# Completion tracking of the routed-row scatters in the combine phase, over its three row buffers

A Trainium2 kernel in raw Bass, reviewed for correctness before it was run.

## The reference

~~~python
import numpy as np
import jax
import jax.numpy as jnp
def _softmax(x, axis=-1):
    return jax.nn.softmax(x, axis=axis)
def _gelu(x):
    return jax.nn.gelu(x, approximate=True)
def _silu(x):
    return jax.nn.silu(x)
def _sigmoid(x):
    return jax.nn.sigmoid(x)
def _layernorm(x, axis=-1, eps=1e-05):
    m = jnp.mean(x, axis=axis, keepdims=True)
    v = jnp.var(x, axis=axis, keepdims=True)
    return (x - m) / jnp.sqrt(v + eps)
def _scatter_add(tgt, idx, src, axis=0):
    return tgt.at[idx].add(src)
def _segment_sum(src, seg, n):
    return jax.ops.segment_sum(src, seg, n)
kernel_name = 'mk_lm_tower_d2_tok_ids768_r4_55d991'
def setup_inputs(seed: int=0):
    np.random.seed(seed)
    _w = jnp.asarray
    def _rec_inputs():
        import jax
        import jax.numpy as jnp
        _rk = jax.random.key(seed)
        x = jax.random.randint(jax.random.fold_in(_rk, 1), (32, 128), 0, 30522, jnp.int32)
        mask_BS_i1_0 = jnp.where(jnp.ones((32, 128), dtype=bool), 1, 0).astype(jnp.int32)
        return (x, mask_BS_i1_0)
    x, mask_BS_i1_0 = _rec_inputs()
    def _L0_tok_setup():
        import jax, jax.numpy as jnp
        import numpy as np
        VOCAB = 30522
        HIDDEN = 192
        MAX_POS = 128
        TYPE_VOCAB = 2
        EPS = 1e-05
        key = jax.random.key(seed)
        k1, k2, k3, k4, k5 = jax.random.split(key, 5)
        B, S = (32, 128)
        return {'input_ids': jax.random.randint(k1, (B, S), 0, VOCAB, dtype=jnp.int64 if jax.config.jax_enable_x64 else jnp.int32), 'token_type_ids': jax.random.randint(k2, (B, S), 0, TYPE_VOCAB, dtype=jnp.int32), 'tok_w': jax.random.normal(k3, (VOCAB, HIDDEN), dtype=jnp.float32), 'pos_w': jax.random.normal(k4, (MAX_POS, HIDDEN), dtype=jnp.float32), 'type_w': jax.random.normal(k5, (TYPE_VOCAB, HIDDEN), dtype=jnp.float32), 'gamma': jnp.ones((HIDDEN,), dtype=jnp.float32), 'beta': jnp.zeros((HIDDEN,), dtype=jnp.float32)}
    _L0_tok_all = _L0_tok_setup()
    _L0_tok_in = {k: v for k, v in _L0_tok_all.items() if k in ('tok_w', 'pos_w', 'type_w', 'gamma', 'beta')}
    del _L0_tok_all
    def _L0_attn_setup():
        import jax, jax.numpy as jnp
        import numpy as np
        B, S, D, H = (8, 512, 192, 192)
        key = jax.random.key(seed)
        kx, kq, kk, kv = jax.random.split(key, 4)
        scale = 1.0 / np.sqrt(D)
        return {'x': jax.random.normal(kx, (B, S, D), dtype=jnp.float32), 'Wq': jax.random.normal(kq, (D, H), dtype=jnp.float32) * scale, 'Wk': jax.random.normal(kk, (D, H), dtype=jnp.float32) * scale, 'Wv': jax.random.normal(kv, (D, H), dtype=jnp.float32) * scale}
    _L0_attn_all = _L0_attn_setup()
    _L0_attn_in = {k: v for k, v in _L0_attn_all.items() if k in ('Wq', 'Wk', 'Wv')}
    del _L0_attn_all
    def _L0_ffn_setup():
        import jax, jax.numpy as jnp
        import numpy as np
        EPS_NORM = 1e-06
        EPS_LN = 1e-05
        def _layernorm(x, g, b):
            mu = jnp.mean(x, axis=-1, keepdims=True)
            var = jnp.mean(jnp.square(x - mu), axis=-1, keepdims=True)
            return (x - mu) * jax.lax.rsqrt(var + EPS_LN) * g + b
        key = jax.random.key(seed)
        ks = jax.random.split(key, 6)
        b, m, d = (8, 256, 192)
        n, p = (64, 16)
        h = 2 * d
        x = jax.random.normal(ks[0], (b, m, d), dtype=jnp.float32)
        phi = jax.random.normal(ks[1], (n, p, d), dtype=jnp.float32)
        ln_g = jnp.ones((n, d), dtype=jnp.float32)
        ln_b = jnp.zeros((n, d), dtype=jnp.float32)
        w1 = jax.random.normal(ks[2], (n, d, h), dtype=jnp.float32) * (1.0 / np.sqrt(d))
        b1 = jax.random.normal(ks[3], (n, h), dtype=jnp.float32) * 0.01
        w2 = jax.random.normal(ks[4], (n, h, d), dtype=jnp.float32) * (1.0 / np.sqrt(h))
        b2 = jax.random.normal(ks[5], (n, d), dtype=jnp.float32) * 0.01
        return {'x': x, 'phi': phi, 'ln_g': ln_g, 'ln_b': ln_b, 'w1': w1, 'b1': b1, 'w2': w2, 'b2': b2}
    _L0_ffn_all = _L0_ffn_setup()
    _L0_ffn_in = {k: v for k, v in _L0_ffn_all.items() if k in ('phi', 'ln_g', 'ln_b', 'w1', 'b1', 'w2', 'b2')}
    del _L0_ffn_all
    def _L1_attn_setup():
        import jax, jax.numpy as jnp
        import numpy as np
        HEADS = 12
        ROPE_THETA = 10000.0
        def _rope(t):
            B, H, N, D = t.shape
            inv_freq = 1.0 / ROPE_THETA ** (jnp.arange(0, D, 2, dtype=jnp.float32) / D)
            freqs = jnp.arange(N, dtype=jnp.float32)[:, None] * inv_freq[None, :]
            freqs = jnp.repeat(freqs, 2, axis=-1)
            cos, sin = (jnp.cos(freqs), jnp.sin(freqs))
            tp = t.reshape(B, H, N, D // 2, 2)
            rot = jnp.stack([-tp[..., 1], tp[..., 0]], axis=-1).reshape(B, H, N, D)
            return t * cos + rot * sin
        key = jax.random.key(seed)
        k1, k2, k3 = jax.random.split(key, 3)
        dim = 192
        x = jax.random.normal(k1, (2, 512, dim), dtype=jnp.float32)
        w_qkv = jax.random.normal(k2, (3 * dim, dim), dtype=jnp.float32) * dim ** (-0.5)
        w_proj = jax.random.normal(k3, (dim, dim), dtype=jnp.float32) * dim ** (-0.5)
        b_proj = jnp.zeros((dim,), dtype=jnp.float32)
        return {'x': x, 'w_qkv': w_qkv, 'w_proj': w_proj, 'b_proj': b_proj}
    _L1_attn_all = _L1_attn_setup()
    _L1_attn_in = {k: v for k, v in _L1_attn_all.items() if k in ('w_qkv', 'w_proj', 'b_proj')}
    del _L1_attn_all
    def _L1_ffn_setup():
        import jax, jax.numpy as jnp
        import numpy as np
        import math
        SQRT_2_OVER_PI = math.sqrt(2.0 / math.pi)
        def gelu(x):
            return x * 0.5 * (1.0 + jnp.tanh(SQRT_2_OVER_PI * (x + 0.044715 * x * x * x)))
        key = jax.random.key(seed)
        ks = jax.random.split(key, 6)
        B, S, D, M, E = (8, 128, 192, 768, 8)
        return {'x': jax.random.normal(ks[0], (B, S, D), dtype=jnp.float32), 'router_w': jax.random.normal(ks[1], (D, E), dtype=jnp.float32) * (1.0 / np.sqrt(D)), 'w1': jax.random.normal(ks[2], (E, D, M), dtype=jnp.float32) * (1.0 / np.sqrt(D)), 'b1': jax.random.normal(ks[3], (E, M), dtype=jnp.float32) * 1e-06, 'w2': jax.random.normal(ks[4], (E, M, D), dtype=jnp.float32) * (1.0 / np.sqrt(M)), 'b2': jax.random.normal(ks[5], (E, D), dtype=jnp.float32) * 1e-06}
    _L1_ffn_all = _L1_ffn_setup()
    _L1_ffn_in = {k: v for k, v in _L1_ffn_all.items() if k in ('router_w', 'w1', 'b1', 'w2', 'b2')}
    del _L1_ffn_all
    return {'x': x, 'mask_BS_i1_0': mask_BS_i1_0, 'L0_tok_tok_w': _L0_tok_in['tok_w'], 'L0_tok_pos_w': _L0_tok_in['pos_w'], 'L0_tok_type_w': _L0_tok_in['type_w'], 'L0_tok_gamma': _L0_tok_in['gamma'], 'L0_tok_beta': _L0_tok_in['beta'], 'L0_attn_Wq': _L0_attn_in['Wq'], 'L0_attn_Wk': _L0_attn_in['Wk'], 'L0_attn_Wv': _L0_attn_in['Wv'], 'L0_ffn_phi': _L0_ffn_in['phi'], 'L0_ffn_ln_g': _L0_ffn_in['ln_g'], 'L0_ffn_ln_b': _L0_ffn_in['ln_b'], 'L0_ffn_w1': _L0_ffn_in['w1'], 'L0_ffn_b1': _L0_ffn_in['b1'], 'L0_ffn_w2': _L0_ffn_in['w2'], 'L0_ffn_b2': _L0_ffn_in['b2'], 'L1_attn_w_qkv': _L1_attn_in['w_qkv'], 'L1_attn_w_proj': _L1_attn_in['w_proj'], 'L1_attn_b_proj': _L1_attn_in['b_proj'], 'L1_ffn_router_w': _L1_ffn_in['router_w'], 'L1_ffn_w1': _L1_ffn_in['w1'], 'L1_ffn_b1': _L1_ffn_in['b1'], 'L1_ffn_w2': _L1_ffn_in['w2'], 'L1_ffn_b2': _L1_ffn_in['b2']}
def reference(x, mask_BS_i1_0, L0_tok_tok_w, L0_tok_pos_w, L0_tok_type_w, L0_tok_gamma, L0_tok_beta, L0_attn_Wq, L0_attn_Wk, L0_attn_Wv, L0_ffn_phi, L0_ffn_ln_g, L0_ffn_ln_b, L0_ffn_w1, L0_ffn_b1, L0_ffn_w2, L0_ffn_b2, L1_attn_w_qkv, L1_attn_w_proj, L1_attn_b_proj, L1_ffn_router_w, L1_ffn_w1, L1_ffn_b1, L1_ffn_w2, L1_ffn_b2):
    import jax
    import jax.numpy as jnp
    def _L0_tok_ref(input_ids, token_type_ids, tok_w, pos_w, type_w, gamma, beta):
        import jax, jax.numpy as jnp
        import numpy as np
        VOCAB = 30522
        HIDDEN = 192
        MAX_POS = 128
        TYPE_VOCAB = 2
        EPS = 1e-05
        S = input_ids.shape[-1]
        emb = tok_w[input_ids] + pos_w[jnp.arange(S)] + type_w[token_type_ids]
        mean = jnp.mean(emb, axis=-1, keepdims=True)
        var = jnp.mean(jnp.square(emb - mean), axis=-1, keepdims=True)
        out = (emb - mean) * gamma * jax.lax.rsqrt(var + EPS) + beta
        return out
    def _L0_attn_ref(x, Wq, Wk, Wv):
        import jax, jax.numpy as jnp
        import numpy as np
        B, S, D, H = (8, 512, 192, 192)
        q = jnp.einsum('bsd,dh->bsh', x, Wq)
        k = jnp.einsum('bsd,dh->bsh', x, Wk)
        v = jnp.einsum('bsd,dh->bsh', x, Wv)
        S_len = x.shape[-2]
        scores = jnp.einsum('bqh,bkh->bqk', q, k)
        tril = jnp.tril(jnp.ones((S_len, S_len), dtype=jnp.float32))
        scores = jnp.where(tril == 0, -jnp.inf, scores)
        attn = jax.nn.softmax(scores, axis=-1)
        return jnp.einsum('bqk,bkh->bqh', attn, v)
    def _L0_ffn_ref(x, phi, ln_g, ln_b, w1, b1, w2, b2):
        import jax, jax.numpy as jnp
        import numpy as np
        EPS_NORM = 1e-06
        EPS_LN = 1e-05
        def _layernorm(x, g, b):
            mu = jnp.mean(x, axis=-1, keepdims=True)
            var = jnp.mean(jnp.square(x - mu), axis=-1, keepdims=True)
            return (x - mu) * jax.lax.rsqrt(var + EPS_LN) * g + b
        phi_n = phi * jax.lax.rsqrt(jnp.sum(jnp.square(phi), axis=0, keepdims=True) + EPS_NORM)
        bsz, m, d = x.shape
        n, p, _ = phi_n.shape
        logits = jnp.einsum('bmd,npd->bmnp', x, phi_n)
        D = jax.nn.softmax(logits, axis=1)
        C = jax.nn.softmax(logits.reshape(bsz, m, n * p), axis=-1)
        Xs = jnp.einsum('bmd,bmnp->bnpd', x, D)
        hdn = _layernorm(Xs, ln_g[:, None, :], ln_b[:, None, :])
        hdn = jnp.einsum('bnpd,ndh->bnph', hdn, w1) + b1[:, None, :]
        hdn = jax.nn.gelu(hdn, approximate=False)
        Ys = jnp.einsum('bnph,nhd->bnpd', hdn, w2) + b2[:, None, :]
        Ys = Ys.reshape(bsz, n * p, d)
        Y = jnp.einsum('bsd,bms->bmd', Ys, C)
        return Y
    def _L1_attn_ref(x, w_qkv, w_proj, b_proj):
        import jax, jax.numpy as jnp
        import numpy as np
        HEADS = 12
        ROPE_THETA = 10000.0
        def _rope(t):
            B, H, N, D = t.shape
            inv_freq = 1.0 / ROPE_THETA ** (jnp.arange(0, D, 2, dtype=jnp.float32) / D)
            freqs = jnp.arange(N, dtype=jnp.float32)[:, None] * inv_freq[None, :]
            freqs = jnp.repeat(freqs, 2, axis=-1)
            cos, sin = (jnp.cos(freqs), jnp.sin(freqs))
            tp = t.reshape(B, H, N, D // 2, 2)
            rot = jnp.stack([-tp[..., 1], tp[..., 0]], axis=-1).reshape(B, H, N, D)
            return t * cos + rot * sin
        B, N, C = x.shape
        H = HEADS
        d = C // H
        scale = d ** (-0.5)
        qkv = x @ w_qkv.T
        q, k, v = jnp.split(qkv, 3, axis=-1)
        def to_heads(t):
            return t.reshape(B, N, H, d).transpose(0, 2, 1, 3)
        q, k, v = map(to_heads, (q, k, v))
        q = _rope(q * scale)
        k = _rope(k)
        attn = jnp.einsum('bhid,bhjd->bhij', q, k)
        attn = jax.nn.softmax(attn, axis=-1)
        out = jnp.einsum('bhij,bhjd->bhid', attn, v)
        out = out.transpose(0, 2, 1, 3).reshape(B, N, C)
        return out @ w_proj.T + b_proj
    def _L1_ffn_ref(x, router_w, w1, b1, w2, b2):
        import jax, jax.numpy as jnp
        import numpy as np
        import math
        SQRT_2_OVER_PI = math.sqrt(2.0 / math.pi)
        def gelu(x):
            return x * 0.5 * (1.0 + jnp.tanh(SQRT_2_OVER_PI * (x + 0.044715 * x * x * x)))
        B, S, D = x.shape
        E = router_w.shape[1]
        T = B * S
        C = T // E
        xf = x.reshape(T, D)
        router_logits = xf @ router_w
        router_probs = jax.nn.softmax(router_logits, axis=-1)
        expert_gate = jnp.max(router_probs, axis=-1)
        expert_index = jnp.argmax(router_probs, axis=-1)
        expert_mask = jax.nn.one_hot(expert_index, E, dtype=xf.dtype)
        position_in_expert = (jnp.cumsum(expert_mask, axis=0) * expert_mask).astype(jnp.int32)
        expert_mask = expert_mask * (position_in_expert < C).astype(xf.dtype)
        expert_mask_flat = jnp.sum(expert_mask, axis=-1)
        expert_gate = expert_gate * expert_mask_flat
        combine = (expert_gate * expert_mask_flat)[:, None, None] * jax.nn.one_hot(expert_index, E, dtype=xf.dtype)[:, :, None] * jax.nn.one_hot(position_in_expert, C, dtype=xf.dtype)
        dispatch = (combine != 0).astype(xf.dtype)
        expert_inputs = jnp.einsum('td,tec->ecd', xf, dispatch)
        h = gelu(jnp.einsum('ecd,edm->ecm', expert_inputs, w1) + b1[:, None, :])
        expert_outputs = gelu(jnp.einsum('ecm,emd->ecd', h, w2) + b2[:, None, :])
        out = jnp.einsum('ecd,tec->td', expert_outputs, combine)
        return out.reshape(B, S, D)
    h = _L0_tok_ref(x, mask_BS_i1_0, L0_tok_tok_w, L0_tok_pos_w, L0_tok_type_w, L0_tok_gamma, L0_tok_beta)
    h = h + _L0_attn_ref(_layernorm(h, axis=-1), L0_attn_Wq, L0_attn_Wk, L0_attn_Wv)
    h = h + _L0_ffn_ref(_layernorm(h, axis=-1), L0_ffn_phi, L0_ffn_ln_g, L0_ffn_ln_b, L0_ffn_w1, L0_ffn_b1, L0_ffn_w2, L0_ffn_b2)
    h = h + _L1_attn_ref(_layernorm(h, axis=-1), L1_attn_w_qkv, L1_attn_w_proj, L1_attn_b_proj)
    h = h + _L1_ffn_ref(_layernorm(h, axis=-1), L1_ffn_router_w, L1_ffn_w1, L1_ffn_b1, L1_ffn_w2, L1_ffn_b2)
    return h
_drawn_inputs = setup_inputs
def setup_inputs(seed=0):
    import zlib
    import numpy as np
    out = dict(_drawn_inputs(seed))
    spreads = {'L0_tok_gamma': (1.0, 0.2),
     'L0_tok_beta': (0.0, 0.1),
     'L0_ffn_ln_g': (1.0, 0.6),
     'L0_ffn_ln_b': (0.0, 0.777),
     'L1_attn_b_proj': (0.0, 0.1)}
    factors = {'L0_ffn_b1': 42.037, 'L0_ffn_b2': 33.677, 'L1_ffn_b1': 64.0, 'L1_ffn_b2': 64.0}
    for name, (base, spread) in spreads.items():
        noise = np.random.default_rng([zlib.crc32(name.encode()), seed]).standard_normal(out[name].shape)
        drawn = base * np.exp(spread * noise) if base else spread * noise
        out[name] = jnp.asarray(drawn.astype(out[name].dtype))
    for name, factor in factors.items():
        out[name] = (out[name] * factor).astype(out[name].dtype)
    return out
~~~

## The kernel before

This version failed with a semaphore race:

~~~text
SemaphoreRace: DVE (I-11253) waits for semaphore $136 scattered >= 32, which can be met by Pool (I-6080) (incremented it to 16), Pool (I-6083) (incremented it to 32) and also by Pool (I-6093) (incremented it to 48), Pool (I-6096) (incremented it to 64): on hardware the wait may pass after either.
~~~

Parts that the change does not touch are left out, as marked.

~~~python
from contextlib import ExitStack
import concourse.bass as bass
from concourse import mybir
import numpy as np
F32 = mybir.dt.float32
F32R = mybir.dt.float32r
I32 = mybir.dt.int32
ALU = mybir.AluOpType
ACT = mybir.ActivationFunctionType
AX_X = mybir.AxisListType.X
ds = bass.ds
P = 128
NB = 32
D = 192
DR = D - P
GB = 4
NG = NB // GB
NE0 = 64
SP_E = 16
NS = NE0 * SP_E
NC = NS // P
H0 = 384
NH = 12
HD = D // NH
NE1 = 8
H1 = 768
CAP = P * NB // NE1
TAG = 2
EPS = 1e-5
EPS_PHI = 1e-6
MASKED = -1e30
# ... lines 32 to 56 left out
class Alloc:
    def __init__(self, nc, ctx):
        self.nc, self.ctx, self.sems = nc, ctx, []
    def sb(self, name, shape, dt=F32):
        return self.ctx.enter_context(self.nc.sbuf_tensor(name, shape, dt))
    def sem(self, name):
        self.sems.append(self.nc.alloc_semaphore(name))
# ... lines 64 to 67 left out
def tower_program(nc, ins, out):
    with ExitStack() as ctx:
        al = Alloc(nc, ctx)
        T = {}
        T["ident"] = al.sb("ident", [P, P])
        T["h"] = al.sb("h_all", [P, NB, D])
        T["half"] = al.sb("minus_half", [P, GB])
        T["minus_upper"] = al.sb("minus_upper", [P, 1])
        T["bank"] = ctx.enter_context(nc.psum_tensor("bank", [P, 8, 512], F32))
        T["xs"] = nc.dram_tensor("slot_sums", [NS, NB, 1 + D], F32, kind="Internal").ap()
        T["lg"] = nc.dram_tensor("slot_logits", [NB, P, NC, P], F32, kind="Internal").ap()
        T["nm_rows"] = nc.dram_tensor("token_neg_max_rows", [NB, P], F32, kind="Internal").ap()
        T["nm"] = al.sb("token_neg_max", [P, NB])
        T["ys"] = nc.dram_tensor("slot_outputs", [NS, NB, D], F32, kind="Internal").ap()
        T["xm"] = nc.dram_tensor("routed_inputs", [NE1 * CAP, TAG + D], F32, kind="Internal").ap()
        with ExitStack() as c1:
            with ExitStack() as c2:
# ... lines 85 to 89 left out
                for n, shape in (("M0", [P, D]), ("M1", [DR, D]), ("Wv0", [P, D]), ("Wv1", [DR, D]),
                                 ("causal", [P, P]), ("pos0", [P, D]), ("dtype", [P, D]),
                                 ("maskf", [P, NB]), ("gamma", [P, D]), ("beta", [P, D]),
                                 ("phiT0", [P, NS]), ("phiT1", [P, NS])):
                    T[n] = a2.sb(n, shape)
                T["ids"] = a2.sb("ids", [P, NB], I32)
                T["phi_norm"], T["xm_filled"] = a2.sb("phi_norm", [P, 2, SP_E]), a2.sem("routed_rows_filled")
                T["zero"] = a2.sb("zero", [P, 4, TAG + D])
# ... lines 98 to 104 left out
def tower_phase(nc, ins, T):
    with ExitStack() as ctx:
# ... lines 107 to 109 left out
        ids, zero = T["ids"], T["zero"]
        maski, type0, type1 = sb("maski", [P, NB], I32), sb("type0", [P, D]), sb("type1", [P, D])
        WqT0, WqT1 = sb("WqT0", [P, D]), sb("WqT1", [DR, D])
        WkT0, WkT1 = sb("WkT0", [P, D]), sb("WkT1", [DR, D])
# ... lines 114 to 154 left out
        U = bank[:, 2:4, 0:2 * (D + 1)].rearrange("p k (j d) -> p k j d", j=2)
# ... lines 156 to 175 left out
        with nc.Block() as block:
# ... lines 177 to 256 left out
            def _(dve):
# ... lines 258 to 396 left out
                st.link(dve.memset(zero[:], 0.0))
                dve.memset(zero[:, :, 1:2], float(NB * P)).then_inc(zeroed, 1)
                dve.wait_ge(tables_in, 6 * 16)
                st.did(dve.tensor_tensor(T["pos0"][:], T["pos0"][:], type0[:], ALU.add))
# ... lines 401 to 616 left out
def expert_phase(nc, T, name, n_exp, hid, src, dst, w1, b1T, w2, b2, act_fn, ln=None, routed_to=None):
    MT = hid // P
# ... lines 619 to 621 left out
    with ExitStack() as ctx:
# ... lines 623 to 676 left out
        with nc.Block() as block:
# ... lines 678 to 736 left out
            if routed:
                @block.gpsimd
                def _(pool):
                    def turn(i):
                        for u in range(2):
                            n = i * 2 + u
                            wait_apart(pool, gated, n + 1)
                            for j in range(4):
                                pool.indirect_dma_start(
                                    out=routed_to,
                                    out_offset=bass.IndirectOffsetOnAxis(ap=numbers[u][:, j, :], axis=0),
                                    in_=ysum[u][:, j, :], in_offset=None, bounds_check=NB * P - 1,
                                    oob_is_err=False, compute_op=ALU.add).then_inc(stored[u], 16)
                    each_pair(pool, turn)
                    for u in range(2):
# ... lines 752 to 903 left out
                    dve.tensor_copy(numbers[u][:], tags[u][:, :, 1:2])
                    dve.wait_ge(act_steps, n + 1)
                    dve.tensor_tensor(ysum[u][:], stage[u][:], tags[u][:, :, 0:1].broadcast_to([P, 4, D]),
                                      ALU.mult).then_inc(gated, 1)
                if ln is not None:
                    slot_stats(0, 0)
                    slot_stats(1, 1)
                    slot_norm(0, 0)
                    slot_norm(1, 1)
                    slot_stats(2, 0)
                split_x(0, 0)
                w1_lo(0, 0)
                if ln is not None:
                    slot_norm(2, 0)
                each_pair(dve, turn)
                if routed:
                    gate(n_exp - 1, 1, turns - 1)
def combine_phase(nc, ins, T, out):
    with ExitStack() as ctx:
        al = Alloc(nc, ctx)
        sb, sem = al.sb, al.sem
        bank, ident, h, half = T["bank"], T["ident"], T["h"], T["half"]
        lg = [sb(f"slot_logits{u}", [P, NC, P]) for u in range(2)]
        nmb = [sb(f"token_neg_max_rows{u}", [P, P]) for u in range(2)]
        ysb = [sb(f"slot_out_and_one{u}", [P, NC, D + 1]) for u in range(2)]
        cT, cinv = sb("combineT", [P, NC, P]), sb("row_inv", [P, 1])
        st6, mv = sb("ln45_stats", [P, 2, 6]), sb("ln45_mean_var", [P, 2, 2])
        ve, rs = sb("ln45_var_eps", [P, 2]), sb("ln45_rstd", [P, 2])
        x4 = sb("x4", [P, D + DR])
        x4hi, x4lo, x4both = sb("x4T_hi", [P, 2 * P], F32R), sb("x4T_lo", [P, P], F32R), sb("x4T_hi_over_lo", [P, P], F32R)
        Wraw = sb("Wqkv", [P, 2, 3 * D])
        Whi, Wlo = sb("Wqkv_hi", [P, 2, 3 * D], F32R), sb("Wqkv_lo", [P, 2, 3 * D], F32R)
        Wp0, Wp1 = sb("Wproj0", [P, D]), sb("Wproj1", [DR + 1, D])
        cos, sin = sb("rope_cos", [P, 2 * D]), sb("rope_sin", [P, 2 * D])
        straight, crossed = sb("rope_straight", [P, 2 * D]), sb("rope_crossed", [P, 2 * D])
        qk = sb("qk_padded", [P, 2 * NH, 2 * HD])
        vs = [sb(f"v_and_one{u}", [P, NH, HD + 1]) for u in range(2)]
        kqT = sb("headsT_kq", [P, 2, 3 * P])
        nmx = sb("head_neg_max", [P, 4, 3])
        pr = sb("probs", [P, 4, 3, P])
        pT = sb("probsT1", [P, 4, 3, P])
        oinv, o = sb("head_inv", [P, NH]), sb("attn_out", [P, D])
        oT0, oT1 = sb("oT0", [P, P]), sb("oT1", [DR + 1, P])
        x5 = [sb(f"x5_rows{k}", [P, 2, TAG + D]) for k in range(3)]
        x5T = sb("x5T", [P, 2, 2, P])
        rw0, rw1 = sb("router0", [P, NE1]), sb("router1", [P, NE1])
        rank, numbers = sb("rank", [P, NE1]), sb("token_numbers", [P, NB])
        upto, ones = sb("upto", [P, P]), sb("ones", [P, P])
        limit, so_far = sb("expert_limit", [P, NE1]), sb("counted_so_far", [P, 2, NE1])
        nlm, lx = sb("router_neg_max", [P, 2]), sb("router_less_max", [P, 2, NE1])
        lex, lsum = sb("router_exp", [P, 2, NE1]), sb("router_sum", [P, 2])
        ranked, first = sb("ranked", [P, 2, NE1]), sb("first", [P, 2])
        onehot, over = sb("onehot", [P, 2, NE1]), sb("over_limit", [P, 2, NE1])
        rows8, row_f = sb("row_by_expert", [P, 2, NE1]), sb("row_of_token", [P, 2])
        to_i = [sb(f"to_i{k}", [P, 2], I32) for k in range(3)]
        W_in, tables_in, router_in = sem("qkv_weights_in"), sem("attn1_tables_in"), sem("router_in")
        lg_in, ys_in = [sem(f"slot_logits_in{u}") for u in range(2)], [sem(f"slot_out_in{u}") for u in range(2)]
        out_stored, scattered, steps = sem("out_stored"), sem("scattered"), sem("combine_vector_steps")
        S = {n: sem(n) for n in (
            "ones_set", "padded", "pool_tables", "vector_tables", "W_hi_ready", "W_split", "C_ready", "C_exp", "Y_done",
            "h2_ready", "ln_var", "ln_rstd", "x4_ready", "x4T_done", "x4_hi_ready", "x4_split",
            "qk_done", "v_done", "v_took", "rope_ready", "qkT_done", "qk_took",
            "S_done", "head_max", "S_exp", "pT_done", "pT_took", "g_done", "o_ready", "oT_done",
            "oT_took", "p_done", "h3_ready", "x5_ready", "x5T_done", "x5T_took", "router_done", "logits_read",
            "router_exped", "chosen", "counted", "counts_read", "placed", "numbered")}
        heads = bank[:, 3, D:D + NH * (HD + 1)].rearrange("p (a d) -> p a d", d=HD + 1)
        x4T = bank[:, 0, 2 * P:4 * P]
        projected = bank[:, 1, 0:D]
        by_expert = bank[:, 7, 0:2 * NE1].rearrange("p (j e) -> p j e", e=NE1)
        NPAIR = NB // 2
        def each_turn(turn):
            def batch(b):
                return b if 0 <= b < NB else None
            def pair(first_turn, t):
                k, odd = divmod(t - first_turn, 2)
                return k if odd == 0 and 0 <= k < NPAIR else None
            for t in range(NB + 6):
                turn(t, t % 2, batch(t + 1), batch(t), batch(t - 1), batch(t - 2), batch(t - 3),
                     pair(5, t), pair(6, t), pair(7, t))
        def bank7_free(eng, a, r, z):
            eng.wait_ge(S["S_exp"], 4 * (NB if a is None else a + 1))
            past(eng, S["counts_read"], r if r is not None else z)
            past(eng, S["logits_read"], r if r is not None else z + 1)
        with nc.Block() as block:
            @block.sync
            def _(sp):
                def load_logits(b):
                    past(sp, S["C_exp"], b - 1)
                    sp.dma_start(lg[b % 2][:], T["lg"][b]).then_inc(lg_in[b % 2], 16)
                    sp.dma_start(nmb[b % 2][:], T["nm_rows"][b, :].partition_broadcast(P)).then_inc(lg_in[b % 2], 16)
                def load_outputs(b):
                    past(sp, S["Y_done"], b - 1)
                    sp.dma_start(ysb[b % 2][:, :, 0:D], T["ys"][:, b, :].rearrange("(c p) d -> p c d", p=P)
                                 ).then_inc(ys_in[b % 2], 16)
                load_logits(0)
                load_outputs(0)
                load_logits(1)
                for t, s in ((Wp0, ins["Wproj"][0:P]), (Wp1, ins["Wproj"][P:D + 1])):
                    sp.dma_start(t[:], s).then_inc(tables_in, 16)
                def turn(t, u, n, y, q, a, p, r, z, w):
                    if t + 1 < NB:
                        load_outputs(t + 1)
                    if t + 2 < NB:
                        load_logits(t + 2)
                    if 0 <= t - 4 < NB:
                        sp.wait_ge(S["h3_ready"], t - 3)
                        sp.dma_start(out[(t - 4) * P:(t - 3) * P, :], h[:, t - 4, :]).then_inc(out_stored, 16)
                each_turn(turn)
                sp.wait_ge(out_stored, 16 * NB)
            @block.gpsimd
            def _(pool):
                for u in range(2):
                    pool.memset(ysb[u][:, :, D:], 1.0).then_inc(S["ones_set"], 1)
                pool.memset(qk[:], 0.0).then_inc(S["padded"], 1)
                for u in range(2):
                    pool.memset(vs[u][:], 1.0).then_inc(S["ones_set"], 1)
                def rsqrt(t, y, p):
                    c = slice(0 if y is not None else 1, 2 if p is not None else 1)
                    pool.wait_ge(S["ln_var"], t + 1)
                    pool.tensor_tensor(rs[:, c], ve[:, c], half[:, c], ALU.pow).then_inc(S["ln_rstd"], 1)
                def turn(t, u, n, y, q, a, p, r, z, w):
                    if w is not None:
                        pool.wait_ge(S["placed"], w + 1)
                        pool.wait_ge(S["numbered"], w + 1)
                        for j in range(2):
                            pool.indirect_dma_start(
                                out=T["xm"], out_offset=bass.IndirectOffsetOnAxis(ap=to_i[w % 3][:, j:j + 1], axis=0),
                                in_=x5[w % 3][:, j, :], in_offset=None, bounds_check=NE1 * CAP - 1,
                                oob_is_err=False).then_inc(scattered, 16)
                    if y is not None or p is not None:
                        rsqrt(t, y, p)
                    if t == 1:
                        pool.memset(upto[:], 1.0).then_inc(S["pool_tables"], 1)
                        pool.memset(ones[:], 1.0).then_inc(S["pool_tables"], 1)
                        pool.wait_ge(S["pool_tables"], 2)
                        pool.affine_select(out=upto[:], in_=upto[:], compare_op=ALU.is_ge, fill=0.0, base=0,
                                           pattern=[[1, P]], channel_multiplier=-1).then_inc(S["pool_tables"], 1)
                    if z is not None:
                        if z == 0:
                            pool.wait_ge(router_in, 64)
                        past(pool, scattered, 32 * (z - 2))
                        pool.tensor_copy(x5[z % 3][:, :, 1:2], numbers[:, 2 * z:2 * z + 2].unsqueeze(2)
                                         ).then_inc(S["numbered"], 1)
                each_turn(turn)
                pool.wait_ge(scattered, 16 * NB)
            @block.tensor
            def _(pe):
                def turn(t, u, n, y, q, a, p, r, z, w):
                    if q is not None:
                        if q == 0:
                            pe.wait_ge(S["W_split"], 1)
                        pe.wait_ge(S["x4_split"], q + 1)
                        past(pe, S["qk_took"], q)
                        past(pe, S["o_ready"], q - 1)
                        for o_, c, done in ((bank[:, 2, 0:2 * D], slice(0, 2 * D), "qk_done"),
                                            (bank[:, 3, 0:D], slice(2 * D, 3 * D), "v_done")):
                            matmuls(pe, o_, [
                                (x4hi[:, 0:P], Whi[:, 0, c]), (x4hi[:, 0:P], Wlo[:, 0, c]), (x4lo[:], Whi[:, 0, c]),
                                (x4both[:], Whi[:, 1, c]), (x4both[:], Wlo[:, 1, c])]).then_inc(S[done], 1)
                    if p is not None:
                        if p == 0:
                            pe.wait_ge(tables_in, 64)
                        pe.wait_ge(S["oT_took"], 2 * p + 2)
                        matmuls(pe, projected, [(oT0[:], Wp0[:]), (oT1[:], Wp1[:])]).then_inc(S["p_done"], 1)
                    if y is not None:
                        if y == 0:
                            pe.wait_ge(S["ones_set"], 5)
                        pe.wait_ge(ys_in[u], 16 * (y // 2 + 1))
                        pe.wait_ge(S["C_exp"], y + 1)
                        past(pe, S["h2_ready"], y)
                        past(pe, S["x4_split"], y)
                        for c in range(NC):
                            last = pe.matmul(bank[:, 0, 0:D + 1], cT[:, c, :], ysb[u][:, c, :],
                                             start=c == 0, stop=c == NC - 1)
                        last.then_inc(S["Y_done"], 1)
                    if r is not None:
                        bank7_free(pe, a, r, z)
                        pe.wait_ge(S["x5_ready"], 2 * r + 2)
                        for j in range(2):
                            for k in range(2):
                                last = pe.transpose(bank[:, 7, (2 * j + k) * P:(2 * j + k + 1) * P],
                                                    x5[r % 3][:, j, TAG + k * DR:TAG + k * DR + P], ident[:])
                        last.then_inc(S["x5T_done"], 1)
                    if z is not None:
                        bank7_free(pe, a, r, z)
                        if z == 0:
                            pe.wait_ge(S["pool_tables"], 3)
                        pe.wait_ge(S["chosen"], z + 1)
                        matmuls(pe, bank[:, 7, 0:2 * NE1], [
                            (upto[:], onehot[:].rearrange("p j e -> p (j e)")),
                            (ones[:], so_far[:].rearrange("p j e -> p (j e)"))]).then_inc(S["counted"], 1)
                    if a is not None:
                        pe.wait_ge(S["S_exp"], 4 * a + 4)
                        for k in range(3):
                            for m in range(4):
                                s, g = divmod(k * 4 + m, 3)
                                last = pe.transpose(bank[:, 4 + k, m * P:(m + 1) * P], pr[:, s, g, :], ident[:])
                            last.then_inc(S["pT_done"], 1)
                    if q is not None:
                        pe.wait_ge(S["rope_ready"], q + 1)
                        past(pe, S["h3_ready"], q - 1)
                        for k in (1, 0):
# ... lines 1106 to 1120 left out
                    if a is not None:
                        pe.wait_ge(S["v_took"], min(a + 2, NB))
                        for k in range(3):
                            pe.wait_ge(S["pT_took"], 3 * a + k + 1)
# ... lines 1125 to 1184 left out
                        past(act, S["router_done"], r)
                        act.activation(x5T[:].rearrange("p j k t -> p (j k t)"), bank[:, 7, :], ACT.Copy
                                       ).then_inc(S["x5T_took"], 1)
                    if z is not None:
                        act.wait_ge(S["logits_read"], z + 1)
                        act.activation(lex[:], lx[:], ACT.Exp).then_inc(S["router_exped"], 1)
                    if a is not None:
                        for k in range(3):
                            act.wait_ge(S["pT_done"], 3 * a + k + 1)
                            past(act, S["g_done"], a)
                            act.activation(pT[:].rearrange("p s g n -> p (s g n)")[:, k * 512:(k + 1) * 512],
                                           bank[:, 4 + k, :], ACT.Copy).then_inc(S["pT_took"], 1)
                    if q is not None:
                        act.wait_ge(S["qkT_done"], q + 1)
                        past(act, S["S_done"], 4 * q)
                        act.activation(kqT[:], bank[:, 1:3, 0:3 * P], ACT.Copy).then_inc(S["qk_took"], 1)
                    if n is not None:
                        exp_combine(n)
                    if y is not None:
                        act.wait_ge(S["x4T_done"], y + 1)
                        past(act, S["v_done"], y)
                        act.activation(x4hi[:], x4T, ACT.Copy).then_inc(S["x4_hi_ready"], 1)
                for k, rows in ((0, slice(0, P)), (1, slice(0, DR)), (1, slice(DR, P))):
                    act.dma_start(Wraw[rows, k, :], ins["Wqkv"][0:P] if k == 0 else ins["Wqkv"][P:D]).then_inc(W_in, 16)
                act.dma_start(cos[:], ins["cos"]).then_inc(tables_in, 16)
                act.dma_start(sin[:], ins["sin"]).then_inc(tables_in, 16)
                act.dma_start(rw0[:], ins["router"][0:P]).then_inc(router_in, 16)
                act.dma_start(rw1[DR:P, :], ins["router"][P:D]).then_inc(router_in, 16)
                act.dma_start(rank[:], ins["rank"].partition_broadcast(P)).then_inc(router_in, 16)
                act.dma_start(numbers[:], ins["numbers"]).then_inc(router_in, 16)
                exp_combine(0)
                act.wait_ge(W_in, 48)
                act.activation(Whi[:], Wraw[:], ACT.Copy).then_inc(S["W_hi_ready"], 1)
                each_turn(turn)
            @block.vector
            def _(dve):
                st = Steps(dve, steps)
                def less_max(b):
                    dve.wait_ge(lg_in[b % 2], 32 * (b // 2 + 1))
                    dve.tensor_tensor(lg[b % 2][:], lg[b % 2][:], nmb[b % 2][:].unsqueeze(1)
                                      .broadcast_to([P, NC, P]), ALU.add).then_inc(S["C_ready"], 1)
                def choose(r):
                    dve.wait_ge(S["router_done"], r + 1)
                    past(dve, S["router_exped"], r)
                    st.link(dve.tensor_reduce(nlm[:], by_expert, AX_X, ALU.max, negate=True))
                    dve.tensor_tensor(lx[:], by_expert, nlm[:].unsqueeze(2).broadcast_to([P, 2, NE1]), ALU.add
                                      ).then_inc(S["logits_read"], 1)
                    dve.wait_ge(S["logits_read"], r + 1)
                    st.link(dve.scalar_tensor_tensor(ranked[:], lx[:], 0.0, rank[:].unsqueeze(1)
                                                     .broadcast_to([P, 2, NE1]), ALU.is_equal, ALU.mult))
                    st.link(dve.tensor_reduce(first[:], ranked[:], AX_X, ALU.max))
                    st.link(dve.tensor_tensor(onehot[:], ranked[:], first[:].unsqueeze(2).broadcast_to([P, 2, NE1]),
                                              ALU.is_equal))
                    dve.tensor_tensor(so_far[:, 1, :], so_far[:, 0, :], onehot[:, 0, :], ALU.add
                                      ).then_inc(S["chosen"], 1)
                def place(z):
                    dve.wait_ge(S["counted"], z + 1)
                    past(dve, scattered, 32 * (z - 2))
                    st.did(dve.tensor_tensor(so_far[:, 0, :], so_far[:, 1, :], onehot[:, 1, :], ALU.add))
                    st.link(dve.tensor_tensor(over[:], by_expert, limit[:].unsqueeze(1).broadcast_to([P, 2, NE1]),
                                              ALU.is_ge))
                    dve.scalar_tensor_tensor(rows8[:], over[:], float(NE1 * CAP), by_expert, ALU.mult, ALU.add
                                             ).then_inc(S["counts_read"], 1)
                    dve.wait_ge(S["counts_read"], z + 1)
                    st.did(dve.tensor_tensor(rows8[:], rows8[:], onehot[:], ALU.mult))
                    dve.wait_ge(S["router_exped"], z + 1)
                    st.did(dve.tensor_reduce(lsum[:], lex[:], AX_X, ALU.add))
                    st.wait()
                    st.did(dve.tensor_reduce(row_f[:], rows8[:], AX_X, ALU.add))
                    st.did(dve.reciprocal(x5[z % 3][:, :, 0:1], lsum[:].unsqueeze(2)))
                    st.wait()
                    dve.tensor_copy(to_i[z % 3][:], row_f[:]).then_inc(S["placed"], 1)
                def turn(t, u, n, y, q, a, p, r, z, w):
                    if a is not None:
                        past(dve, S["S_exp"], 4 * a)
                        for s in range(4):
                            dve.wait_ge(S["S_done"], 4 * a + s + 1)
                            dve.tensor_reduce(nmx[:, s, :], group4(bank[:, 4 + s, :])[:, 0:3], AX_X, ALU.max,
                                              negate=True).then_inc(S["head_max"], 1)
                    if q is not None:
                        src = bank[:, 2, 0:2 * D]
                        pairs = src.rearrange("p (m two) -> p m two", two=2)
                        cp = crossed[:].rearrange("p (m two) -> p m two", two=2)
                        sp_ = sin[:].rearrange("p (m two) -> p m two", two=2)
                        if q == 0:
                            dve.wait_ge(tables_in, 64)
                            dve.wait_ge(S["padded"], 1)
                        dve.wait_ge(S["qk_done"], q + 1)
                        st.did(dve.tensor_tensor(straight[:], src, cos[:], ALU.mult))
                        st.did(dve.tensor_tensor(cp[:, :, 0:1], pairs[:, :, 1:2], sp_[:, :, 0:1], ALU.mult))
                        st.did(dve.tensor_tensor(cp[:, :, 1:2], pairs[:, :, 0:1], sp_[:, :, 1:2], ALU.mult))
                        st.wait()
                        past(dve, S["qkT_done"], q)
                        dve.tensor_tensor(qk[:, :, 0:HD], straight[:].rearrange("p (a d) -> p a d", d=HD),
                                          crossed[:].rearrange("p (a d) -> p a d", d=HD), ALU.add
                                          ).then_inc(S["rope_ready"], 1)
                    if p is not None:
                        dve.wait_ge(S["p_done"], p + 1)
                        dve.tensor_tensor(h[:, p, :], projected, h[:, p, :], ALU.add).then_inc(S["h3_ready"], 1)
                    if y is not None:
                        dve.wait_ge(S["Y_done"], y + 1)
                        st.link(dve.reciprocal(cinv[:], bank[:, 0, D:D + 1]))
                        dve.scalar_tensor_tensor(h[:, y, :], bank[:, 0, 0:D], cinv[:, 0:1], h[:, y, :],
                                                 ALU.mult, ALU.add).then_inc(S["h2_ready"], 1)
                    if p is not None:
                        wait_apart(dve, S["h3_ready"], p + 1)
                        st.did(dve.bn_stats(st6[:, 1, :], h[:, p, :]))
                    if y is not None:
                        wait_apart(dve, S["h2_ready"], y + 1)
                        st.did(dve.bn_stats(st6[:, 0, :], h[:, y, :]))
                    if p is not None or y is not None:
                        st.wait_apart()
                        if p is not None:
                            st.did(dve.bn_aggr(mv[:, 1, :], st6[:, 1, :]))
                        if y is not None:
                            st.did(dve.bn_aggr(mv[:, 0, :], st6[:, 0, :]))
                        st.wait()
                        c = slice(0 if y is not None else 1, 2 if p is not None else 1)
                        dve.tensor_scalar(ve[:, c], mv[:, c, 1], EPS, None, ALU.add).then_inc(S["ln_var"], 1)
                    if n is not None:
                        less_max(n)
                    if z is not None:
                        place(z)
                    if y is not None:
                        dve.wait_ge(S["ln_rstd"], t + 1)
                        past(dve, S["x4T_done"], y)
                        dve.tensor_scalar(x4[:, 0:D], h[:, y, :], mv[:, 0, 0:1], rs[:, 0:1], ALU.subtract, ALU.mult)
                        dve.tensor_scalar(x4[:, D:], h[:, y, P:D], mv[:, 0, 0:1], rs[:, 0:1], ALU.subtract, ALU.mult
                                          ).then_inc(S["x4_ready"], 1)
                    if r is not None:
                        choose(r)
                    if p is not None:
                        dve.wait_ge(S["ln_rstd"], t + 1)
                        past(dve, scattered, 32 * (p // 2 - 2))
                        dve.tensor_scalar(x5[p // 2 % 3][:, p % 2, TAG:], h[:, p, :], mv[:, 1, 0:1], rs[:, 1:2],
                                          ALU.subtract, ALU.mult).then_inc(S["x5_ready"], 1)
                    if a is not None:
                        dve.wait_ge(S["g_done"], a + 1)
                        st.link(dve.reciprocal(oinv[:], heads[:, :, HD]))
                        past(dve, S["oT_done"], a)
                        dve.tensor_tensor(o[:].rearrange("p (a d) -> p a d", d=HD), heads[:, :, 0:HD],
                                          oinv[:].unsqueeze(2).broadcast_to([P, NH, HD]), ALU.mult
                                          ).then_inc(S["o_ready"], 1)
                    if y is not None:
                        dve.wait_ge(S["x4_hi_ready"], y + 1)
                        past(dve, S["v_done"], y)
                        dve.tensor_tensor(x4lo[:], x4T[:, 0:P], x4hi[:, 0:P].bitcast(F32), ALU.subtract)
                        dve.scalar_tensor_tensor(x4both[:], x4hi[:, P:2 * P].bitcast(F32), T["minus_upper"][:, 0:1],
                                                 x4T[:, P:2 * P], ALU.mult, ALU.add).then_inc(S["x4_split"], 1)
                less_max(0)
                dve.memset(oT1[DR:DR + 1, :], 1.0).then_inc(S["ones_set"], 1)
                dve.wait_ge(S["W_hi_ready"], 1)
                dve.tensor_tensor(Wlo[:], Wraw[:], Whi[:].bitcast(F32), ALU.subtract).then_inc(S["W_split"], 1)
                st.did(dve.memset(so_far[:], 0.0))
                dve.wait_ge(router_in, 64)
                dve.tensor_scalar(limit[:], rank[:], float(NE1 + 1), -float(CAP), ALU.subtract, ALU.mult)
                st.wait()
                st.did(dve.tensor_scalar(so_far[0:1, 0, :], rank[0:1, :], float(NE1), -float(CAP), ALU.subtract,
                                         ALU.mult))
                dve.memset(rw1[0:DR, :], 0.0).then_inc(S["vector_tables"], 1)
                st.wait()
                each_turn(turn)
def hidden_bias(b):
    return np.ascontiguousarray(b.reshape(b.shape[0], -1, P).transpose(2, 1, 0))
def host_layout(inputs):
    a = {k: np.asarray(v) for k, v in inputs.items()}
    return {
        "ids": np.ascontiguousarray(a["x"].T), "mask": np.ascontiguousarray(a["mask_BS_i1_0"].T),
        "tok": a["L0_tok_tok_w"], "pos": a["L0_tok_pos_w"], "type": a["L0_tok_type_w"],
        "gamma": a["L0_tok_gamma"], "beta": a["L0_tok_beta"],
        "WqT": np.ascontiguousarray(a["L0_attn_Wq"].T), "WkT": np.ascontiguousarray(a["L0_attn_Wk"].T),
        "Wv": a["L0_attn_Wv"],
        "ln_g": np.ascontiguousarray(a["L0_ffn_ln_g"].T), "ln_b": np.ascontiguousarray(a["L0_ffn_ln_b"].T),
        "Wqkv": np.ascontiguousarray(a["L1_attn_w_qkv"].T), "Wproj": np.ascontiguousarray(np.concatenate([a["L1_attn_w_proj"].T, a["L1_attn_b_proj"][None, :]])),
        "router": a["L1_ffn_router_w"],
        "numbers": np.ascontiguousarray(np.arange(NB * P, dtype=np.float32).reshape(NB, P).T),
        "rank": np.arange(NE1, 0, -1, dtype=np.float32), **rope_tables(),
        "w1_0": a["L0_ffn_w1"], "w2_0": a["L0_ffn_w2"], "b2_0": a["L0_ffn_b2"],
        "b1_0": hidden_bias(a["L0_ffn_b1"]),
        "w1_1": a["L1_ffn_w1"], "w2_1": a["L1_ffn_w2"], "b2_1": a["L1_ffn_b2"],
        "b1_1": hidden_bias(a["L1_ffn_b1"]),
        "phiT": np.ascontiguousarray(a["L0_ffn_phi"].reshape(NS, D).T),
    }
def rope_tables():
    freq = 1.0 / np.float32(10000.0) ** (np.arange(0, HD, 2, dtype=np.float32) / np.float32(HD))
    angle = np.arange(P, dtype=np.float32)[:, None] * freq[None, :].astype(np.float32)
    cos = np.repeat(np.cos(angle), 2, axis=1)
    sin = np.stack([-np.sin(angle), np.sin(angle)], axis=-1).reshape(P, HD)
    q_and_k = lambda t: np.concatenate([np.tile(t, NH) * np.float32(HD ** -0.5), np.tile(t, NH)], axis=1)
    return {"cos": q_and_k(cos).astype(np.float32), "sin": q_and_k(sin).astype(np.float32)}
def kernel(**inputs):
    from concourse import bacc
    from concourse.bass_utils import run_bass_kernel_spmd
    nc = bacc.Bacc("TRN2", target_bir_lowering=False, num_devices=1)
    arrays = host_layout(inputs)
    ins = {n: nc.dram_tensor(f"in_{n}", v.shape, mybir.dt.from_np(v.dtype), kind="ExternalInput").ap()
           for n, v in arrays.items()}
    out = nc.dram_tensor("out", (NB, P, D), F32, kind="ExternalOutput").ap()
# ... lines 1383 to 1386 left out
~~~

## The change

The combine phase scatters each pair of token tiles from one of three rotating SBUF row buffers into the DRAM tensor of routed inputs. The change gives each buffer its own completion semaphore in place of one counter shared by all scatters. Every engine about to refill a buffer then waits only for that buffer's earlier scatters, at a threshold counted in uses of the buffer. At the end Pool waits for the full total of each of the three semaphores.

~~~diff
--- before.py
+++ after.py
@@ -957,9 +957,10 @@
         rows8, row_f = sb("row_by_expert", [P, 2, NE1]), sb("row_of_token", [P, 2])
         to_i = [sb(f"to_i{k}", [P, 2], I32) for k in range(3)]
         W_in, tables_in, router_in = sem("qkv_weights_in"), sem("attn1_tables_in"), sem("router_in")
         lg_in, ys_in = [sem(f"slot_logits_in{u}") for u in range(2)], [sem(f"slot_out_in{u}") for u in range(2)]
-        out_stored, scattered, steps = sem("out_stored"), sem("scattered"), sem("combine_vector_steps")
+        out_stored, steps = sem("out_stored"), sem("combine_vector_steps")
+        scattered = [sem(f"scattered{k}") for k in range(3)]
         S = {n: sem(n) for n in (
             "ones_set", "padded", "pool_tables", "vector_tables", "W_hi_ready", "W_split", "C_ready", "C_exp", "Y_done",
             "h2_ready", "ln_var", "ln_rstd", "x4_ready", "x4T_done", "x4_hi_ready", "x4_split",
             "qk_done", "v_done", "v_took", "rope_ready", "qkT_done", "qk_took",
@@ -1028,9 +1029,9 @@
                         for j in range(2):
                             pool.indirect_dma_start(
                                 out=T["xm"], out_offset=bass.IndirectOffsetOnAxis(ap=to_i[w % 3][:, j:j + 1], axis=0),
                                 in_=x5[w % 3][:, j, :], in_offset=None, bounds_check=NE1 * CAP - 1,
-                                oob_is_err=False).then_inc(scattered, 16)
+                                oob_is_err=False).then_inc(scattered[w % 3], 16)
                     if y is not None or p is not None:
                         rsqrt(t, y, p)
                     if t == 1:
                         pool.memset(upto[:], 1.0).then_inc(S["pool_tables"], 1)
@@ -1040,13 +1041,14 @@
                                            pattern=[[1, P]], channel_multiplier=-1).then_inc(S["pool_tables"], 1)
                     if z is not None:
                         if z == 0:
                             pool.wait_ge(router_in, 64)
-                        past(pool, scattered, 32 * (z - 2))
+                        past(pool, scattered[z % 3], 32 * (z // 3))
                         pool.tensor_copy(x5[z % 3][:, :, 1:2], numbers[:, 2 * z:2 * z + 2].unsqueeze(2)
                                          ).then_inc(S["numbered"], 1)
                 each_turn(turn)
-                pool.wait_ge(scattered, 16 * NB)
+                for k in range(3):
+                    pool.wait_ge(scattered[k], 32 * ((NPAIR + 2 - k) // 3))
             @block.tensor
             def _(pe):
                 def turn(t, u, n, y, q, a, p, r, z, w):
                     if q is not None:
@@ -1238,9 +1240,9 @@
                     dve.tensor_tensor(so_far[:, 1, :], so_far[:, 0, :], onehot[:, 0, :], ALU.add
                                       ).then_inc(S["chosen"], 1)
                 def place(z):
                     dve.wait_ge(S["counted"], z + 1)
-                    past(dve, scattered, 32 * (z - 2))
+                    past(dve, scattered[z % 3], 32 * (z // 3))
                     st.did(dve.tensor_tensor(so_far[:, 0, :], so_far[:, 1, :], onehot[:, 1, :], ALU.add))
                     st.link(dve.tensor_tensor(over[:], by_expert, limit[:].unsqueeze(1).broadcast_to([P, 2, NE1]),
                                               ALU.is_ge))
                     dve.scalar_tensor_tensor(rows8[:], over[:], float(NE1 * CAP), by_expert, ALU.mult, ALU.add
@@ -1314,9 +1316,9 @@
                     if r is not None:
                         choose(r)
                     if p is not None:
                         dve.wait_ge(S["ln_rstd"], t + 1)
-                        past(dve, scattered, 32 * (p // 2 - 2))
+                        past(dve, scattered[p // 2 % 3], 32 * (p // 6))
                         dve.tensor_scalar(x5[p // 2 % 3][:, p % 2, TAG:], h[:, p, :], mv[:, 1, 0:1], rs[:, 1:2],
                                           ALU.subtract, ALU.mult).then_inc(S["x5_ready"], 1)
                     if a is not None:
                         dve.wait_ge(S["g_done"], a + 1)
~~~

## The check

The check is the build for the chip, then a run in the instruction-level simulator with its race detector on. The run must end, and the outputs must be finite and agree with the reference within bounds. The ways it can end:

A. it passes
B. a data race: two accesses to the same memory (SBUF, PSUM or DRAM) that nothing orders, a PSUM bank conflict among them
C. a semaphore race: a wait that different increments can meet, or an increment or clear that is not ordered with a wait and can change what the wait sees
D. deadlock or hang: instructions wait on each other for ever, whether the build finds the cycle, the simulator stops, or the run times out
E. NaN or inf turns up in an output or on the way
F. wrong values: finite, but they differ from the reference by more than the check allows
G. a read of memory that was never written or still holds another tile's data, or an access out of bounds
H. the build refuses the kernel: no space, an operand or instruction that the hardware rules do not allow, or a check of the builder such as low-precision accumulation
I. the chip stops the program with an error

## The review, before the run

**What failed before.** At `p == 6` (turn 9) DVE waited for `scattered >= 32`. Pair 1's scatters need only `placed` and `numbered` at 2, both reached in turn 8, so they could already be in flight. The DMA page of the Trainium skill says DMAs sharing a semaphore can fill each other's counts and asks for one semaphore per in-flight slot. The change follows that rule.

**Thresholds.** Pair k uses slot `k % 3`, and each use adds 2 × 16 = 32. The earlier uses of that slot number `k // 3`.
- Pool (`32 * (z // 3)`): z = 3 waits for 32 on slot 0, and z = 15 waits for 160 (pairs 0, 3, 6, 9, 12). Correct.
- `place(z)` uses the same expression.
- Row write (`scattered[p // 2 % 3], 32 * (p // 6)`): p = 6 and 7 both give slot 0 and 32; p = 31 gives slot 0 and 160. Both halves of a pair agree, because `(2k+1) // 6 == k // 3`.
- Final waits: `(NPAIR + 2 - k) // 3` gives 6, 5, 5, which totals 16 pairs, so every DMA is awaited.

**Can a later increment meet a wait?** The next increments on pair k's slot after its waits are pair k's own scatters. Those follow `pool.wait_ge(S["placed"], w + 1)` and `pool.wait_ge(S["numbered"], w + 1)`.
- `placed` for k comes at the end of `place(k)`, DVE turn 2k+6. It follows DVE's row waits in turns 2k+3 and 2k+4 and the wait inside `place(k)`.
- `numbered` follows Pool's own wait.
- So at each wait the semaphore can reach at most the awaited value.
- The two DMAs of a pair may finish in either order, but no wait uses an odd multiple of 16.

**Buffer reuse.**
- Among the scatters, `x5[k % 3]` and `to_i[k % 3]` are read only by their own slot's, so waiting on that slot is enough.
- PE also reads `x5` in the transposes. Those precede the `counted` matmul on PE, then `place`, then the scatter, so the scatter wait covers them.
- Column 0 (`reciprocal`) is closed by `st.wait()` before the copy that increments `placed`. Column 1 is closed by `numbered`.
- No reader depended on the old wait covering other slots.

**Deadlock.** Pair k's row write is in DVE turn 2k+3. It needs pair k−3's scatter, issued in Pool turn 2k+1, which needs `place(k-3)` in DVE turn 2k. All of these are earlier. In the drain, w = 15 falls in turn 37, the last of `NB + 6` = 38 turns. `ln_var` rises once in each of turns 0 to 34, so its `t + 1` thresholds hold.

**DRAM destinations.** Rows are expert offset plus a running position, so each token's row is distinct. A position at `CAP` or beyond gains `NE1 * CAP` and is dropped by `bounds_check`. Scatters need no order among themselves if overlap is judged on actual rows. The final three waits put them all before the reads in the next phase.

**Other DMA semaphores here.** `lg_in` and `ys_in` are per buffer, and reloads are gated by `C_exp` and `Y_done`. `W_in`, `tables_in`, `router_in` and `out_stored` are waited only at their totals. The mixed `ones_set` is waited only at 5, its total.

**Build.** Two more semaphores come from `al.sem`, the same allocator as the other lists. The failing one was number 136 with about 70 allocated after it, under 256. All visible uses of `scattered` are indexed.

**Numerics.** No arithmetic changes.

**Least trust.** The routed expert phase runs after the old stopping point and is largely not shown. Its visible scatters use `stored[u]` per buffer behind `gated`, the same sound pattern. Its accumulating rows are distinct by token number, and empty rows carry `NB * P`, which is out of bounds. A leftover race there or a routing flip is the main remaining risk.

A 0.80, B 0.05, C 0.06, D 0.02, E 0.01, F 0.04, G 0.01, H 0.01, I 0.00

Forecast: A

## The result

The version passed the check. It also gave the right result on a Trainium2 chip.

## Why

**What the earlier run decides.** With one shared semaphore the detector refused a DVE wait for `scattered >= 32`. Pool increments to 16 and 32 could meet it, and so could those to 48 and 64. By value, the first two belong to pair 0 and the next two to pair 1.

The old expression `32 * (p // 2 - 2)` first gives 32 at `p == 6`, DVE turn 9. Just before that wait stands `dve.wait_ge(S["ln_rstd"], t + 1)`, met by Pool's `rsqrt` in turn 9. In that Pool turn the `w` block, which issues pair 1's scatters, stands ahead of `rsqrt`. Both pairs' scatters had therefore been issued, and 32 could be a mixture of the two.

**Row buffers.** Pair k uses slot `k % 3`, and its scatters now carry `.then_inc(scattered[w % 3], 16)`. The refill waits on the same slot: `past(dve, scattered[p // 2 % 3], 32 * (p // 6))`. For `p == 6` this is slot 0 at 32, which only pair 0 can supply. Pair 1 counts on slot 1, and slot 0's next scatters belong to pair 3.

Pair 3's scatters need `placed` at 4. `place(3)` is in DVE turn 12, after the row writes of turns 9 and 10. The semaphore therefore cannot pass the awaited value before the wait. The same holds for every k, since scatter k follows `place(k)`, which follows the waits of pair k.

**Tags and offsets.** Pool's write of column 1 and DVE's writes of column 0 and `to_i` follow `scattered[z % 3]` at `32 * (z // 3)`. Scatter k waits for both `placed` and `numbered`, so Pool's wait is also behind it.

**Two DMAs on one semaphore.** A pair's two scatters still share a counter and may be in flight together. This is safe because every wait is at a multiple of 32, the total of all scatters of that slot that can be issued before the wait passes.

**Order given up.** The old threshold was meant to cover all earlier pairs up to k−3. The new one covers one slot. Nothing needs more: the other slots are separate buffers, and their scatters are awaited when those slots are refilled or, for the last use of each slot, by Pool's final waits.

**The end.** `32 * ((NPAIR + 2 - k) // 3)` with 16 pairs gives 192, 160 and 160, which are the totals of the 6, 5 and 5 pairs that use slots 0, 1 and 2. Together they make 512, the old `16 * NB`, so no scatter is left unawaited before the next phase.

**Small slips that would have broken it (not run).**
- Keeping `32 * (p // 2 - 2)` with split semaphores: `p == 8` is pair 4, and its row write in DVE turn 11 would wait for 64 on slot 1. Only pair 1 has added 32 there. The next 32 come from pair 4's scatters, which need `place(4)` in DVE turn 14, later in the same queue. DVE would wait for its own later work.
- Writing `p // 3` for `p // 6`: at `p == 3`, DVE turn 6 would wait for 32 from pair 1. Pair 1's scatters need `place(1)` in DVE turn 8, again later on DVE.
- Waiting 16 short of the threshold in the row write at `p == 6`: either scatter of pair 0 could meet it, which is the same kind of race again.

**What the evidence does not settle.** The earlier run names one DVE wait by instruction number; that it is the row write at `p == 6` is read from its threshold and the increments listed. It does not say whether the Pool wait or the one in `place` would have been refused as well. The pass covers the whole kernel, but no run leaves out one of the three new waits, so how much each matters rests on reading. `past` is among the lines left out; that it skips a wait at zero is inferred.

## On a chip

A simulator pass with the race detector leaves open the real completion timing of the scatters and the arithmetic behind the router's equality test; the chip run, which gave the right result, covers the arithmetic for the inputs it used and the timing for that run alone. That the separate counters matter on silicon rests on "DMA: Bandwidth & Descriptors" of the Trainium skill, which reports stale data on trn2 when two DMAs in flight shared a semaphore.

## The review in hindsight

The forecast was right. The step that decided it was "So at each wait the semaphore can reach at most the awaited value", reached by showing that pair k's own scatters, the next increments on its slot, stand behind all of pair k's waits through `placed` and `numbered`. The counts for both ends of the loop, the turn order given under Deadlock and the totals 6, 5 and 5 dealt with the ways to hang on these semaphores or to leave a scatter unawaited.

One step was weaker than the code allows. On the earlier failure the review says pair 1's scatters "could already be in flight". Program order gives more: DVE waits for `ln_rstd` at 10 first, and Pool issues pair 1's scatters before the `rsqrt` that brings it there, so they are always issued by then. This did not affect the forecast.

The routed expert phase was named as least trusted. The pass shows no fault there.

## What to carry to other kernels

When one DMA semaphore is split into one per buffer, recompute each threshold as the earlier uses of that buffer times the increments per use, and check it at the first reuse and at the last trip. Then show that the next increment on that semaphore cannot be issued until the wait has passed. Where two DMAs share a counter, check that no wait can be met by different increments, as here, where every wait stands at the full total of all that can be issued before it passes. Check that each final wait equals the total of its own semaphore.
